# A change to a kernel

A Trainium2 kernel in Tile for eight cores. Each change is traced through the code before it is run; then its result is given, and at the end why.

## The inputs

From the reference program:

~~~python
kernel_name = 'mk_adaln_d1_jaxref_r8_61d2ea'
~~~

The reference program's inputs, by name, type and shape, before any split over the cores:

~~~text
L0_attn_x: bfloat16 [4, 512, 128]
L0_attn_Wd_q_w: bfloat16 [128, 64]
L0_attn_Wd_q_b: bfloat16 [64]
L0_attn_Wu_q_w: bfloat16 [64, 128]
L0_attn_Wu_q_b: bfloat16 [128]
L0_attn_Wq_r_w: bfloat16 [64, 128]
L0_attn_Wq_r_b: bfloat16 [128]
L0_attn_Wk_r_w: bfloat16 [128, 128]
L0_attn_Wk_r_b: bfloat16 [128]
L0_attn_Wd_kv_w: bfloat16 [128, 64]
L0_attn_Wd_kv_b: bfloat16 [64]
L0_attn_Wu_k_w: bfloat16 [64, 128]
L0_attn_Wu_k_b: bfloat16 [128]
L0_attn_Wu_v_w: bfloat16 [64, 128]
L0_attn_Wu_v_b: bfloat16 [128]
L0_attn_Wo_w: bfloat16 [128, 128]
L0_attn_Wo_b: bfloat16 [128]
L0_ffn_Wg: bfloat16 [128, 8]
L0_ffn_W1: bfloat16 [8, 128, 512]
L0_ffn_b1: bfloat16 [8, 512]
L0_ffn_W2: bfloat16 [8, 512, 128]
L0_ffn_b2: bfloat16 [8, 128]
L0_c: bfloat16 [4, 128]
L0_wmod: bfloat16 [128, 768]
~~~

## The kernel

This version passes the check below.

~~~python
from contextlib import ExitStack
import numpy as np
import concourse.bass as bass
from concourse import mybir
F32, BF, F16, I32 = mybir.dt.float32, mybir.dt.bfloat16, mybir.dt.float16, mybir.dt.int32
ALU = mybir.AluOpType
ACT = mybir.ActivationFunctionType
AX = mybir.AxisListType
GROUP = [list(range(8))]
D, S, NQ, H, HD, E, FF = 128, 512, 256, 16, 8, 8, 512
TOPK = 512
NT = 64
SLACK = 0.125
SAFE = 80.0
BIAS_MM = {1, 2, 3, 5}
WARM1, WARM2 = 9, 0
def input_shard_spec():
    return {"L0_attn_x": (("core_a", "core_b"), None, None), "L0_c": (("core_a", "core_b"), None)}
def _consts():
    import ml_dtypes
    p = np.arange(128)
    hb = (p[:, None] // 8 == p[None, :] // 8).astype(float)
    oz = np.zeros((128, 4, 32))
    for r in range(4):
        oz[:, r, 8 * r : 8 * r + 8] = 1
    c16 = np.concatenate([hb, oz.reshape(128, 128)], 1).astype(np.float16)
    rmask = ((p[:, None] // 8) % 4 == np.arange(4)[None]).astype(np.float32)
    hmask = (p[:, None] // 8 == np.arange(16)[None]).astype(np.float32)
    c32 = np.concatenate([rmask, hmask], 1).astype(np.float32)
    pos = np.arange(S, dtype=np.float32)
    ang = pos * np.float32(1.0 / 64)
    cs, sn = np.cos(ang), np.sin(ang)
    rope = np.stack([cs - 1, cs - 1, -sn, sn])
    rope = rope.astype(np.float32)
    rope = np.ascontiguousarray(rope.reshape(4, 2, 128, 2).transpose(0, 1, 3, 2)).reshape(4, S)
    sel = np.zeros((4, 32))
    sel[0, 0] = sel[1, 1] = sel[2, 0] = sel[3, 1] = 1
    iota = np.repeat(np.arange(1, NT + 1)[:, None], 8, 1).reshape(1, -1)
    iota = np.broadcast_to(iota, (128, NT * 8)).astype(ml_dtypes.bfloat16)
    return c16, c32, rope, sel.astype(np.float16), iota
def kernel(tc, ins, outs):
    nc = tc.nc
    pe, act, dve, pool, sp = nc.tensor, nc.scalar, nc.vector, nc.gpsimd, nc.sync
    A = {k[len("L0_") :]: v for k, v in ins.items()}
    out = outs[0]
    c16_h, c32_h, rope_h, sel_h, iota_h = _consts()
    c16_d = nc.inline_tensor(c16_h, name="k_c16")
    c32_d = nc.inline_tensor(c32_h, name="k_c32")
    rope_d = nc.inline_tensor(rope_h, name="k_rope")
    sel_d = nc.inline_tensor(sel_h, name="k_sel")
    iota_d = nc.inline_tensor(iota_h, name="k_iota")
    row = lambda ap: ap[:].rearrange("(o n) -> o n", o=1)
    with ExitStack() as es:
        sb = es.enter_context(tc.sbuf_pool(name="sb", bufs=1))
        def T(shape, dt, name):
            return sb.tile(shape, dt, name=name)
        region = ExitStack()
        region.enter_context(tc.manual_schedule())
        col = lambda ap: ap[:].rearrange("(n o) -> n o", o=1)
        xt = T([128, 4, 128], BF, "xt")
        sp.dma_start(out=xt[:].rearrange("p (h n) d -> p h n d", h=2), in_=A["attn_x"][0].rearrange("(h p n) d -> p h n d", p=128, n=2))
        act.preload_act_table_set("natural_log_exp_and_others")
        wmod = T([128, 768], BF, "wmod")
        act.dma_start(out=wmod[:], in_=A["wmod"][:, :])
        wq2 = T([64, 2, 128], BF, "wq2")
        act.dma_start(out=wq2[:, 1, :], in_=A["attn_Wu_q_w"][:, :])
        ident = T([128, 128], F16, "ident")
        pool.memset(ident[:], 0.0)
        pool.affine_select(out=ident[:], in_=ident[:], pattern=[[-1, 128]], compare_op=ALU.not_equal, fill=1.0, base=0, channel_multiplier=1)
        b1w = T([128, 3, FF], BF, "b1w")
        ccol = T([128, 1], BF, "ccol")
        bdc = T([128, 1], BF, "bdc")
        bcol = T([128, 4], BF, "bcol")
        with nc.allow_non_contiguous_dma(reason="single columns"):
            pool.dma_start(out=ccol[:], in_=A["c"][:, :].rearrange("o d -> d o"))
            pool.dma_start(out=bdc[0:64, :], in_=col(A["attn_Wd_q_b"]))
            for i, k in enumerate(("Wq_r_b", "Wu_q_b", "Wu_v_b", "Wk_r_b")):
                pool.dma_start(out=bcol[:, i : i + 1], in_=col(A["attn_" + k]))
                if i == 1:
                    pool.dma_start(out=bdc[64:128, :], in_=col(A["attn_Wd_kv_b"]))
        wd = T([128, 128], BF, "wd")
        sp.dma_start(out=wd[:, 0:64], in_=A["attn_Wd_q_w"][:, :])
        sp.dma_start(out=wd[:, 64:128], in_=A["attn_Wd_kv_w"][:, :])
        wkv = T([128, 2, 128], BF, "wkv")
        sp.dma_start(out=wkv[64:128, 0, :], in_=A["attn_Wu_k_w"][:, :])
        wkr = T([128, 128], BF, "wkr")
        sp.dma_start(out=wkr[:], in_=A["attn_Wk_r_w"][:, :])
        sp.dma_start(out=wq2[:, 0, :], in_=A["attn_Wq_r_w"][:, :])
        sp.dma_start(out=wkv[64:128, 1, :], in_=A["attn_Wu_v_w"][:, :])
        c32 = T([128, 20], F32, "c32")
        sp.dma_start(out=c32[:], in_=c32_d[:, :])
        rmask, hmask = c32[:, 0:4], c32[:, 4:20]
        c16 = T([128, 256], F16, "c16")
        sp.dma_start(out=c16[:], in_=c16_d[:, :])
        hb, oz = c16[:, 0:128], c16[:, 128:256]
        rope = T([4, S], F32, "rope")
        sp.dma_start(out=rope[:], in_=rope_d[:, :])
        sel = T([4, 32], F16, "sel")
        sp.dma_start(out=sel[:], in_=sel_d[:, :])
        wo = T([128, 128], BF, "wo")
        sp.dma_start(out=wo[:], in_=A["attn_Wo_w"][:, :])
        bo = T([1, 128], BF, "bo")
        sp.dma_start(out=bo[:], in_=row(A["attn_Wo_b"]))
        w1 = T([128, E, FF], BF, "w1")
        w2 = T([128, E, 4, 128], BF, "w2")
        for i in range(2):
            e = slice(4 * i, 4 * i + 4)
            sp.dma_start(out=w2[:, e], in_=A["ffn_W2"][e].rearrange("e (c p) h -> p e c h", p=128))
        b1r = T([32, 128], BF, "b1r")
        sp.dma_start(out=b1r[:], in_=A["ffn_b1"][:, :].rearrange("e (c f) -> (e c) f", f=128))
        for i in range(2):
            e = slice(4 * i, 4 * i + 4)
            sp.dma_start(out=w1[:, e, :], in_=A["ffn_W1"][e].rearrange("e d f -> d e f"))
        wg = T([128, E], BF, "wg")
        sp.dma_start(out=wg[:], in_=A["ffn_Wg"][:, :])
        b2 = T([E, 128], BF, "b2")
        sp.dma_start(out=b2[:], in_=A["ffn_b2"][:, :])
        iota = T([128, NT, 8], BF, "iota")
        sp.dma_start(out=iota[:].rearrange("p a b -> p (a b)"), in_=iota_d[:, :])
        pid_pool = nc.gpsimd.partition_id()
        off_pool = nc.gpsimd.snap((pid_pool % 2) * NQ)
        nhalf_pool = nc.gpsimd.snap((pid_pool % 2) * 2)
        xof = T([128, 2, 128], F32, "xof")
        ones16 = T([128, 128], F16, "ones16")
        dve.memset(ones16[:], 1.0)
        eps = T([128, 1], F32, "eps")
        dve.memset(eps[:], 1e-5)
        onesb = T([128, 256], BF, "onesb")
        dve.memset(onesb[:], 1.0)
        brw = T([128, 3, 128], BF, "brw")
        dve.memset(brw[:, 0, :], 1.0078125 / TOPK / NT)
        dve.memset(brw[:, 1, :], -1.359375 / 2048 / NT)
        dve.memset(brw[:, 2, :], 1.359375 / 2048)
        vz = T([128, 4, H, 32], F16, "vz")
        KT = T([128, S], F16, "KT")
        QM = T([128, 4, NQ], F16, "QM")
        KT0 = T([32, S], F16, "KT0")
        QM0 = T([32, NQ], F16, "QM0")
        modc = T([128, 4], F32, "modc")
        gab = T([128, 2, 128], F16, "gab")
        wog = T([128, 128], F16, "wog")
        bog = T([1, 128], F16, "bog")
        b2g = T([E, 128], F16, "b2g")
        w2g = T([128, E, 4, 128], F16, "w2g")
        b1c = T([128, 32], F32, "b1c")
        flag = T([1, 1], I32, "flag")
        attnT = T([128, NQ], F16, "attnT")
        MM = dict(skip_group_check=True)
        bq = T([128, 1], F32, "bq")
        bvc = T([128, 1], F16, "bvc")
        zbs = T([128, 1], F16, "zbs")
        sa16 = T([128, 1], F16, "sa16")
        zk = T([128, 4], F16, "zk")
        z4 = T([128, 4], F16, "z4")
        ropeq = T([4, NQ], F32, "ropeq")
        scc = T([128, 128], F16, "scc")
        hT = T([128, S], F16, "hT")
        wkc = T([128, 128], F16, "wkc")
        wqc = T([128, 132], F16, "wqc")
        wvc = T([128, 128], F16, "wvc")
        sq = T([128, S + NQ], BF, "sq")
        qf = T([128, NQ], F16, "qf")
        attn = ExitStack()
        pA = attn.enter_context(tc.psum_pool(name="pA", bufs=1))
        nd = pA.tile([128, 512], F32, name="nd")
        aux = pA.tile([128, 512], F32, name="aux")
        num, den = nd[:, 0:NQ], nd[:, NQ : 2 * NQ]
        pools = {}
        ppool = attn.enter_context(tc.sbuf_pool(name="pp", bufs=5))
        SC = lambda g: (pools["p1"] if g % 2 else pA).tile([128, 1536], F32, name="sc")
        units = [(4 * j + r, half) for r in (1, 2, 3, 0) for half in range(2) for j in (1, 2, 3, 0)]
        groups = [units[i : i + 3] for i in range(0, len(units), 3)]
        first = set()
        def scores(g):
            us, sc = groups[g], SC(g)
            for t in range(2):
                for i, (h, half) in enumerate(us):
                    j, r = h // 4, h % 4
                    kt = 2 * half + t
                    kk, qq = (KT[32 * j : 32 * j + 32], QM[32 * j : 32 * j + 32, r, :]) if h else (KT0, QM0[:])
                    pe.matmul(sc[:, 512 * i + 256 * t : 512 * i + 256 * t + 256], lhsT=kk[:, 128 * kt : 128 * kt + 128], rhs=qq, start=True, stop=True, tile_position=(32 * j, 0), **MM)
            return sc
        pts, pss = {}, {}
        def exps(g, sc):
            w = 512 * len(groups[g])
            pt = ppool.tile([128, 1536], BF, name="pt")
            act.activation(pt[:, 0:w], sc[:, 0:w], ACT.Exp, scale=1.0 / 12)
            pts[g] = pt
        def sums(g):
            n = len(groups[g])
            ps = ppool.tile([128, 3, NQ], BF, name="ps")
            pv = pts[g][:, 0 : 512 * n].rearrange("p (i t q) -> p i t q", i=n, t=2)
            dve.tensor_tensor(ps[:, 0:n, :], pv[:, :, 0, :], pv[:, :, 1, :], ALU.add)
            pss[g] = ps
        def values(b):
            for k, which in ((0, 0), (1, 0), (0, 1)):
                for u in range(4 * b, 4 * b + 4):
                    (h, half), (g, i) = units[u], divmod(u, 3)
                    j, r = h // 4, h % 4
                    kt = 2 * half + k
                    st_ = j not in first
                    first.add(j)
                    lhsT, rhs, dst = (vz[:, kt, h, :], pts[g][:, 512 * i + 256 * k : 512 * i + 256 * k + 256], num) if which == 0 else (oz[:, 32 * r : 32 * r + 32], pss[g][:, i, :], den)
                    pe.matmul(dst[32 * j : 32 * j + 32, :], lhsT=lhsT, rhs=rhs, start=st_, stop=b == 7, tile_position=(0, 32 * j), **MM)
        with tc.psum_pool(name="p0", bufs=1) as p0:
            pid_pe = nc.tensor.partition_id()
            off_pe = nc.tensor.snap((pid_pe % 2) * NQ)
            B = [p0.tile([128, 512], F32, name=f"B{i}") for i in range(3)]
            wdp, wqp, wkp, wvp = B[0][:, 0:128], B[0][:, 256:388], aux[:, 256:384], nd[:, 256:384]
            modp, bqp, zbp, bvp = B[1][:, 0:4], B[1][:, 8:9], B[1][:, 9:10], nd[:, 384:385]
            htp = [nd[:, 0:256], B[2][:, 0:256]]
            ktp, qtp, vp = [B[2][:, 0:256], nd[:, 0:256]], aux[:, 0:256], aux
            pe.matmul(B[0][:, 400:401], lhsT=ident[:], rhs=ident[:, 0:1], start=True, stop=True, **MM)
            sce = T([128, 1], F32, "sce")
            act.activation(sce[:], ccol[:], ACT.Exp, scale=-1.0)
            st = T([128, 4, 6], F32, "st")
            mv = T([128, 4, 2], F32, "mv")
            scr = T([128, 1], F32, "scr")
            ccf = T([128, 1], F32, "ccf")
            sc1 = T([128, 1], F16, "sc1")
            agg = lambda n: dve.bn_aggr(mv[:, n, :], st[:, n, :])
            dve.bn_stats(st[:, 0, :], xt[:, 0, :])
            dve.bn_stats(st[:, 1, :], xt[:, 1, :])
            agg(0)
            dve.bn_stats(st[:, 2, :], xt[:, 2, :])
            agg(1)
            dve.bn_stats(st[:, 3, :], xt[:, 3, :])
            agg(2)
            dve.tensor_copy(ccf[:], ccol[:])
            agg(3)
            dve.tensor_scalar(sce[:], sce[:], 1.0, None, ALU.add)
            pe.matmul(wdp, lhsT=wd[:], rhs=ident[:], start=True, stop=True, **MM)
            wdT = T([128, 128], F16, "wdT")
            lnv = T([128, 4], F32, "lnv")
            act.activation(lnv[:], mv[:, :, 1], ACT.Ln, bias=eps[:], scale=1.0)
            rs = T([128, 4], F32, "rs")
            act.activation(rs[:], lnv[:], ACT.Exp, scale=-0.5)
            act.activation(wdT[:], wdp, ACT.Copy)
            dve.reciprocal(scr[:], sce[:])
            dve.tensor_scalar(sc1[:], ccf[:], scr[:], None, ALU.mult)
            xn = T([128, 4, 128], F16, "xn")
            def norm(n):
                dve.tensor_scalar(xn[:, n, :], xt[:, n, :], mv[:, n, 0:1], rs[:, n : n + 1], ALU.subtract, ALU.mult)
                pe.matmul(htp[n // 2][:, 128 * (n % 2) : 128 * (n % 2) + 128], lhsT=xn[:, n, :], rhs=ident[:], start=True, stop=True, **MM)
            for i, j in enumerate((0, 1, 3, 4)):
                pe.matmul(modp[:, i : i + 1], lhsT=wmod[:, 128 * j : 128 * j + 128], rhs=sc1[:], start=True, stop=i % 2 == 0, **MM)
                if i % 2:
                    pe.matmul(modp[:, i : i + 1], lhsT=ident[:], rhs=ones16[:, 0:1], start=False, stop=True, **MM)
            norm(2)
            norm(3)
            dve.tensor_copy(modc[:], modp)
            pe.matmul(wkp, lhsT=wdT[64:128, :], rhs=wkv[64:128, 0, :], start=True, stop=False, **MM)
            pe.matmul(wkp, lhsT=ident[:], rhs=wkr[:], start=False, stop=True, **MM)
            act.activation(wkc[:], wkp, ACT.Copy)
            norm(0)
            norm(1)
            act.activation(hT[:, 256:512], htp[1], ACT.Copy, scale=modc[:, 1:2])
            for i in range(2):
                pe.matmul(wqp[:, 0:128], lhsT=wdT[0:64, :], rhs=wq2[:, i, :], start=i == 0, stop=i == 1, **MM)
            dve.tensor_copy(sa16[:], modc[:, 0:1])
            dve.tensor_scalar(hT[:, 0:256], htp[0], modc[:, 1:2], None, ALU.mult)
            for o, c in ((128, slice(0, 2)), (130, slice(1, 2)), (131, slice(0, 1))):
                pe.matmul(wqp[:, o : o + c.stop - c.start], lhsT=wdT[0:64, :], rhs=wq2[:, 0, c], start=True, stop=True, **MM)
            act.activation(wqc[:], wqp, ACT.Copy)
            pool.memset(vz[:], 0.0)
            pool.tensor_copy(xof[:], xt[:, bass.ds(nhalf_pool, 2), :])
            for z, w in ((zk, wkr), (z4, ident)):
                pool.tensor_copy(z[:, 0:2], w[:, 0:2])
                pool.tensor_copy(z[:, 2:3], w[:, 1:2])
                pool.tensor_copy(z[:, 3:4], w[:, 0:1])
            pool.tensor_copy(ropeq[:], rope[:, bass.ds(off_pool, NQ)])
            qown = hT[:, bass.ds(off_pe, NQ)]
            pe.matmul(ktp[1], lhsT=wkc[:], rhs=hT[:, 256:512], start=True, stop=True, **MM)
            pe.matmul(bqp, lhsT=wqc[:, 0:128], rhs=sa16[:], start=True, stop=False, **MM)
            for i in range(2):
                pe.matmul(bqp, lhsT=wq2[:, i, :], rhs=bdc[0:64, :], start=False, stop=False, **MM)
            for i in range(2):
                pe.matmul(bqp, lhsT=ident[:], rhs=bcol[:, i : i + 1], start=False, stop=i == 1, **MM)
            pe.matmul(zbp, lhsT=wq2[:, 0, :], rhs=bdc[0:64, :], start=True, stop=False, **MM)
            pe.matmul(zbp, lhsT=ident[:], rhs=bcol[:, 0:1], start=False, stop=True, **MM)
            pe.matmul(ktp[0], lhsT=wkc[:], rhs=hT[:, 0:256], start=True, stop=True, **MM)
            pe.matmul(qtp, lhsT=wqc[:, 0:128], rhs=qown, start=True, stop=True, **MM)
            dve.tensor_copy(bq[:], bqp)
            act.activation(KT[:, 0:256], ktp[0], ACT.Copy)
            act.activation(KT[:, 256:512], ktp[1], ACT.Copy)
            dve.tensor_scalar(QM[:, 1, :], qtp, bq[:], rmask[:, 1:2], ALU.add, ALU.mult)
            sc0 = scores(0)
            exps(0, sc0)
            dve.tensor_copy(zbs[:], zbp)
            dve.tensor_scalar(qf[:], qtp, bq[:], None, ALU.add)
            for r in (2, 3, 0):
                pool.tensor_scalar(QM[:, r, :], qf[:], rmask[:, r : r + 1], None, ALU.mult)
        with attn, tc.psum_pool(name="p1", bufs=1) as p1:
            pools["p1"] = p1
            scs = [sc0, scores(1)]
            dve.tensor_scalar(scc[:], ones16[:], ccf[:], scr[:], ALU.mult, ALU.mult)
            pe.matmul(wvp, lhsT=wdT[64:128, :], rhs=wkv[64:128, 1, :], start=True, stop=True, **MM)
            dve.tensor_copy(wvc[:], wvp)
            pe.matmul(bvp, lhsT=wkv[64:128, 1, :], rhs=bdc[64:128, :], start=True, stop=False, **MM)
            pe.matmul(bvp, lhsT=ident[:], rhs=bcol[:, 2:3], start=False, stop=False, **MM)
            pe.matmul(bvp, lhsT=wvc[:], rhs=sa16[:], start=False, stop=True, **MM)
            dve.tensor_copy(bvc[:], bvp)
            for n in range(4):
                pe.matmul(vp[:, 128 * n : 128 * n + 128], lhsT=hT[:, 128 * n : 128 * n + 128], rhs=wvc[:], start=True, stop=True, **MM)
            for n in range(4):
                vzn = vz[:, n].rearrange("p h m -> p (h m)")
                vzv = bass.AP(vzn.tensor, vzn.offset, [list(vzn.ap[0]), [128, 4], [40, 4], [1, 8]])
                dve.tensor_copy(vzv, vp[:, 128 * n : 128 * n + 128].rearrange("p (j r d) -> p j r d", j=4, r=4))
            zt = T([4, S + NQ], F16, "zt")
            zb = T([4, 2], F32, "zb")
            nm = T([128, 2], F32, "nm")
            bad = T([128, 1], BF, "bad")
            bof = T([1, 128], F32, "bof")
            gm = T([128, 256], F32, "gm")
            gs = T([128, 256], F32, "gs")
            gr = T([128, 256], F32, "gr")
            def rope_zk():
                for i, (w, z) in enumerate(((wqc[:, 128:132], zbs[:]), (zk[:], bcol[:, 3:4]))):
                    pe.matmul(nd[0:4, i : i + 1], lhsT=z4[:], rhs=z, start=True, stop=False, **MM)
                    pe.matmul(nd[0:4, i : i + 1], lhsT=w, rhs=sa16[:], start=False, stop=True, **MM)
                pe.matmul(aux[0:4, :], lhsT=zk[:], rhs=hT[:], start=True, stop=True, **MM)
                dve.tensor_copy(zb[:], nd[0:4, 0:2])
                dve.scalar_tensor_tensor(zt[:, 0:S], aux[0:4, :], zb[:, 1:2], rope[:], ALU.add, ALU.mult)
            def rope_zq():
                pe.matmul(aux[0:4, 0:NQ], lhsT=wqc[:, 128:132], rhs=qown, start=True, stop=True, **MM)
                dve.scalar_tensor_tensor(zt[:, S:], aux[0:4, 0:NQ], zb[:, 0:1], ropeq[:], ALU.add, ALU.mult)
            def rope_k():
                pe.matmul(aux[0:32, :], lhsT=sel[:], rhs=zt[:, 0:S], start=True, stop=True, **MM)
                dve.tensor_tensor(KT0[:], aux[0:32, :], KT[0:32, :], ALU.add)
            def rope_q():
                pe.matmul(aux[0:32, 0:NQ], lhsT=sel[:], rhs=zt[:, S:], start=True, stop=True, **MM)
                dve.tensor_tensor(QM0[:], aux[0:32, 0:NQ], QM[0:32, 0, :], ALU.add)
            def squares():
                pool.tensor_tensor(sq[:, 0:S], KT[:], KT[:], ALU.mult)
                pool.tensor_tensor(sq[:, S:], qf[:], qf[:], ALU.mult)
            def squares0():
                pool.tensor_tensor(sq[0:8, 0:S], KT0[0:8, :], KT0[0:8, :], ALU.mult)
                pool.tensor_tensor(sq[0:8, S:], QM0[0:8, :], QM0[0:8, :], ALU.mult)
            def norm_k():
                pe.matmul(aux[:], lhsT=hb, rhs=sq[:, 0:S], start=True, stop=True, **MM)
                dve.reduce_max(nm[:, 0:1], aux[:], axis=AX.X)
            def norm_q():
                pe.matmul(aux[:, 0:NQ], lhsT=hb, rhs=sq[:, S:], start=True, stop=True, **MM)
                dve.reduce_max(nm[:, 1:2], aux[:, 0:NQ], axis=AX.X)
                dve.tensor_scalar(bad[:], nm[:, 0:1], nm[:, 1:2], float((12 * SAFE) ** 2), ALU.mult, ALU.is_ge)
            def guard():
                pe.matmul(aux[:, 0:1], lhsT=ones16[:], rhs=bad[:], start=True, stop=True, **MM)
                dve.tensor_copy(flag[:], aux[0:1, 0:1])
            def gates():
                for i, j in enumerate((2, 5)):
                    pe.matmul(aux[:, 128 * i : 128 * i + 128], lhsT=scc[:], rhs=wmod[:, 128 * j : 128 * j + 128], start=True, stop=True, **MM)
                dve.tensor_copy(gr[:], aux[:, 0:256])
                pool.tensor_scalar(gs[:], gr[:], 0.0, 2.0, ALU.is_ge, ALU.mult)
                pool.tensor_scalar(gs[:], gs[:], -1.0, None, ALU.add)
                pool.tensor_tensor(gm[:], gs[:], gr[:], ALU.mult)
                pool.tensor_scalar(gm[:], gm[:], 0.25, None, ALU.max)
                pool.tensor_tensor(gab[:].rearrange("p a b -> p (a b)"), gs[:], gm[:], ALU.mult)
            def zero_b1():
                pool.memset(b1w[:], 0.0)
                sp.dma_start(out=b1w[0:1], in_=A["ffn_b1"][0:3, :].rearrange("e (o f) -> o e f", o=1))
            def fold_o():
                pe.matmul(aux[0:1, 0:128], lhsT=bvc[:], rhs=wo[:], start=True, stop=True, **MM)
                dve.tensor_tensor(bof[:], aux[0:1, 0:128], bo[:], ALU.add)
                pool.tensor_tensor(wog[:], wo[:], gab[:, 0, :], ALU.mult)
                pool.tensor_tensor(bog[:], bof[:], gab[0:1, 0, :], ALU.mult)
            def fold_b1():
                pe.matmul(aux[:, 0:32], lhsT=b1r[:], rhs=ident[0:32, 0:32], start=True, stop=True, **MM)
                dve.tensor_copy(b1c[:], aux[:, 0:32])
            def fold_w2(e):
                pool.tensor_tensor(w2g[:, e], w2[:, e], gab[:, 1:2, :].to_broadcast([128, 4, 128]), ALU.mult)
            def fold_b2():
                pool.tensor_tensor(b2g[:], b2[:], gab[0:E, 1, :], ALU.mult)
            w2f = [lambda e=e: fold_w2(e) for e in range(E)]
            extra = [[squares, gates], [rope_zk], [rope_zq], [rope_k], [rope_q, squares0], [w2f[0], w2f[1], zero_b1, fold_b1], [norm_k], [norm_q], [guard], [fold_o, fold_b2, w2f[2], w2f[3], w2f[4]], [w2f[5], w2f[6], w2f[7]]]
            after = {2: 0, 3: 1, 4: 2, 6: 3, 7: 4, 8: 5, 10: 6}
            for g, us in enumerate(groups):
                if g:
                    exps(g, scs[g])
                if g in after:
                    values(after[g])
                for f in extra[g]:
                    f()
                if g + 2 < len(groups):
                    scs.append(scores(g + 2))
                sums(g)
            values(7)
            dum = SC(0)
            def warm(n, dst=dum):
                for _ in range(n):
                    pe.matmul(dst[:, 0:256], lhsT=ident[:], rhs=hT[:, 0:256], start=True, stop=True, **MM)
            x1p = aux[:, 0:NQ]
            for n in range(2):
                pe.matmul(x1p[:, 128 * n : 128 * n + 128], lhsT=onesb[0:1, 0:128], rhs=bog[:], start=n == 0, stop=False, **MM)
            warm(4)
            dens = T([128, NQ], F32, "dens")
            for n in range(2):
                q = slice(128 * n, 128 * n + 128)
                act.activation(dens[:, q], den[:, q], ACT.Ln)
            for n in range(2):
                q = slice(128 * n, 128 * n + 128)
                act.activation(dens[:, q], dens[:, q], ACT.Exp, scale=-1.0)
                dve.tensor_tensor(attnT[:, q], num[:, q], dens[:, q], ALU.mult)
            fl = nc.values_load(flag[0:1, 0:1], min_val=0, max_val=256)
            with tc.If(fl > 0):
                with tc.sbuf_pool(name="sp3", bufs=1) as s3:
                    ps = SC(1)
                    sps, sc3, num3, den3 = ps[:, 0:512], ps[:, 512:768], ps[:, 1024:1280], ps[:, 1280:1536]
                    dve.tensor_copy(KT[0:8, :], KT0[0:8, :])
                    dve.tensor_copy(QM[0:32, 0, :], QM0[:])
                    qall = s3.tile([128, NQ], F16, name="qall")
                    dve.tensor_tensor(qall[:], QM[:, 0, :], QM[:, 1, :], ALU.add)
                    dve.tensor_tensor(qall[:], qall[:], QM[:, 2, :], ALU.add)
                    dve.tensor_tensor(qall[:], qall[:], QM[:, 3, :], ALU.add)
                    vt = s3.tile([128, 4, 128], F16, name="vt")
                    for n in range(4):
                        vzn = vz[:, n].rearrange("p h m -> p (h m)")
                        vzv = bass.AP(vzn.tensor, vzn.offset, [list(vzn.ap[0]), [128, 4], [40, 4], [1, 8]])
                        dve.tensor_copy(vt[:, n, :].rearrange("p (j r d) -> p j r d", j=4, r=4), vzv)
                    hcol = s3.tile([128, 1], F32, name="hcol")
                    mx = s3.tile([128, 2], F32, name="mx")
                    mh = s3.tile([128, 2, 128], BF, name="mh")
                    qh = s3.tile([128, NQ], F16, name="qh")
                    pt3 = s3.tile([128, NQ], BF, name="pt3")
                    rd3 = s3.tile([128, NQ], F32, name="rd3")
                    dve.memset(attnT[:], 0.0)
                    with tc.For_i(0, H, 1) as h:
                        dve.tensor_copy(hcol[:], hmask[:, bass.ds(h, 1)])
                        dve.tensor_scalar(qh[:], qall[:], hcol[:], None, ALU.mult)
                        for qt in range(2):
                            pe.matmul(sps, lhsT=qh[:, 128 * qt : 128 * qt + 128], rhs=KT[:], start=True, stop=True, **MM)
                            dve.reduce_max(mx[:, qt : qt + 1], sps, axis=AX.X)
                            dve.tensor_scalar(mh[:, qt, :], ident[:], mx[:, qt : qt + 1], -1.0, ALU.mult, ALU.mult)
                        for kt in range(4):
                            for qt in range(2):
                                q = slice(128 * qt, 128 * qt + 128)
                                pe.matmul(sc3[:, q], lhsT=KT[:, 128 * kt : 128 * kt + 128], rhs=qh[:, q], start=True, stop=False, **MM)
                                pe.matmul(sc3[:, q], lhsT=ones16[:], rhs=mh[:, qt, :], start=False, stop=True, **MM)
                            act.activation(pt3[:], sc3, ACT.Exp, scale=1.0 / 12)
                            pe.matmul(num3, lhsT=vt[:, kt, :], rhs=pt3[:], start=kt == 0, stop=kt == 3, **MM)
                            pe.matmul(den3, lhsT=ones16[:], rhs=pt3[:], start=False, stop=kt == 3, **MM)
                        dve.reciprocal(rd3[:], den3)
                        dve.scalar_tensor_tensor(rd3[:], num3, hcol[:], rd3[:], ALU.mult, ALU.mult)
                        dve.tensor_tensor(attnT[:], attnT[:], rd3[:], ALU.add)
            for n in range(2):
                q = slice(128 * n, 128 * n + 128)
                pe.matmul(x1p[:, q], lhsT=attnT[:, q], rhs=wog[:], start=False, stop=True, **MM)
            x1 = T([128, 2, 128], F32, "x1")
            dve.tensor_tensor(x1[:].rearrange("p n d -> p (n d)"), x1p, xof[:].rearrange("p n d -> p (n d)"), ALU.add)
            warm(WARM1)
        with tc.psum_pool(name="p4", bufs=1) as p4:
            HP = lambda shape, dt=F32: p4.tile(shape, dt, name="hp", bufs=3)
            MS = lambda shape: p4.tile(shape, F32, name="ms", bufs=1)
            ypb = [p4.tile([128, 512], F32, name=f"yp{i}") for i in range(4)]
            yp = lambda e, n: ypb[(0, 0, 1, 1, 2, 2, 3, 0)[e]][:, 256 * ((0, 1, 0, 1, 0, 1, 0, 0)[e]) + 128 * n : 256 * ((0, 1, 0, 1, 0, 1, 0, 0)[e]) + 128 * n + 128]
            st2 = T([128, 2, 6], F32, "st2")
            mv2 = T([128, 2, 2], F32, "mv2")
            for n in range(2):
                dve.bn_stats(st2[:, n, :], x1[:, n, :])
            for n in range(2):
                dve.bn_aggr(mv2[:, n, :], st2[:, n, :])
            ln2 = T([128, 2], F32, "ln2")
            act.activation(ln2[:], mv2[:, :, 1], ACT.Ln, bias=eps[:], scale=1.0)
            rs2 = T([128, 2], F32, "rs2")
            act.activation(rs2[:], ln2[:], ACT.Exp, scale=-0.5)
            xn2 = T([128, 2, 128], F16, "xn2")
            h2 = T([128, NQ], F16, "h2")
            wm = MS([128, 256])
            warm(WARM2, wm)
            h2p = [HP([128, 128]) for _ in range(2)]
            lgp = HP([128, 2, E])
            for n in range(2):
                dve.tensor_scalar(xn2[:, n, :], x1[:, n, :], mv2[:, n, 0:1], rs2[:, n : n + 1], ALU.subtract, ALU.mult)
                pe.matmul(h2p[n][:], lhsT=xn2[:, n, :], rhs=ident[:], start=True, stop=True, **MM)
            warm(2, wm)
            for n in range(2):
                q = slice(128 * n, 128 * n + 128)
                dve.tensor_scalar(h2[:, q], h2p[n][:], modc[:, 3:4], modc[:, 2:3], ALU.mult, ALU.add)
                pe.matmul(lgp[:, n, :], lhsT=h2[:, q], rhs=wg[:], start=True, stop=True, **MM)
            lg = T([128, E, 2], F32, "lg")
            dve.tensor_copy(lg[:], lgp[:].rearrange("p n e -> p e n"))
            lx = T([128, 8, 2], F32, "lx")
            with tc.collective(replica_groups=GROUP, shared_outs=[lx[:]], sems=1) as cc:
                (recv,) = cc.sems
                cc.remote_dma_broadcast_einops(lx[:], lg[:], remote_sem=recv, rearrange="R p S n -> S p R n")
                cc.wait_inc(recv, 16, acquire=[lx[:]])
            gt = T([128, E, 2], F32, "gt")
            mk = T([128, 8, 2], F32, "mk")
            msk = T([128, 8, 2], F32, "msk")
            rr = [T([128, 16], F32, f"rr{i}") for i in range(3)]
            db = [T([128, 16], BF, f"db{i}") for i in range(3)]
            nn = [T([128, 1], F32, f"nn{i}") for i in range(3)]
            lxf = lx[:].rearrange("p r n -> p (r n)")
            def bracket():
                pn = T([128, 2], BF, "pn")
                scrap = T([128, 16], F32, "scrap")
                dve.tensor_scalar(scrap[:], lxf, 1e-20, 0.0, ALU.max, ALU.add, accum_out=pn[:, 0:1])
                dve.tensor_scalar(scrap[:], lxf, 0.0, 0.0, ALU.min, ALU.add, accum_out=pn[:, 1:2])
                br = MS([128, 2])
                pe.matmul(br[:, 0:1], lhsT=brw[:, 0, :], rhs=pn[:, 0:1], start=True, stop=False, **MM)
                pe.matmul(br[:, 0:1], lhsT=brw[:, 1, :], rhs=pn[:, 1:2], start=False, stop=True, **MM)
                pe.matmul(br[:, 1:2], lhsT=brw[:, 2, :], rhs=pn[:, 1:2], start=True, stop=True, **MM)
                rw = T([128, 1], F32, "rw")
                dve.reciprocal(rw[:], br[:, 0:1])
                dve.tensor_scalar(rr[0][:], lxf, br[:, 1:2], rw[:], ALU.subtract, ALU.mult)
                dve.tensor_scalar(db[0][:], rr[0][:], -1.0, float(NT), ALU.max, ALU.min)
            def search(it, hook=None):
                cnt = MS([128, NT])
                for v0 in (0, 8):
                    ind = T([128, NT, 8], BF, f"ind{v0}")
                    dve.tensor_tensor(ind[:], db[it][:, v0 : v0 + 8].unsqueeze(1).to_broadcast([128, NT, 8]), iota[:], ALU.is_ge)
                    for v in range(8):
                        pe.matmul(cnt[:], lhsT=ones16[:], rhs=ind[:, :, v], start=(v0 + v == 0), stop=(v0 + v == 15), **MM)
                if hook:
                    hook()
                junk = T([128, NT], F32, "junk")
                off = -SLACK if it < 2 else 0.0
                dve.tensor_scalar(junk[:], cnt[:], float(TOPK) - 0.5, off, ALU.is_ge, ALU.add, accum_out=nn[it][:])
                if it < 2:
                    s = NT / (1.0 + SLACK)
                    dve.tensor_scalar(db[it + 1][:], rr[it][:], nn[it][:], s, ALU.subtract, ALU.mult)
                else:
                    dve.tensor_scalar(msk[:].rearrange("p r n -> p (r n)"), db[2][:], nn[2][:], None, ALU.is_ge)
            def refine(it):
                s = NT / (1.0 + SLACK)
                dve.tensor_scalar(rr[it + 1][:], rr[it][:], nn[it][:], s, ALU.subtract, ALU.mult)
            def gate_act():
                act.activation(gt[:], lg[:], ACT.Tanh, scale=0.5)
            def gate_dve():
                dve.tensor_scalar(gt[:], gt[:], 0.5, 0.5, ALU.mult, ALU.add)
            hids = {}
            def w1mm(k):
                e, c2 = k // 2, k % 2
                if c2 == 0:
                    hids[e] = hpool.tile([128, 4, NQ], BF, name="hid")
                hp = HP([128, 2, NQ])
                bm = k in BIAS_MM
                for t in range(2):
                    c = 2 * c2 + t
                    if bm:
                        pe.matmul(hp[:, t, :], lhsT=b1w[:, e, 128 * c : 128 * c + 128], rhs=onesb[:], start=True, stop=False, **MM)
                    pe.matmul(hp[:, t, :], lhsT=w1[:, e, 128 * c : 128 * c + 128], rhs=h2[:], start=not bm, stop=True, **MM)
                if bm:
                    act.activation(hids[e][:, 2 * c2 : 2 * c2 + 2, :], hp[:], ACT.Gelu)
                else:
                    for t in range(2):
                        c = 2 * c2 + t
                        act.activation(hids[e][:, c, :], hp[:, t, :], ACT.Gelu, bias=b1c[:, 4 * e + c : 4 * e + c + 1])
            def w2mm(e):
                for n in range(2):
                    for c in range(4):
                        pe.matmul(yp(e, n), lhsT=hids[e][:, c, 128 * n : 128 * n + 128], rhs=w2g[:, e, c, :], start=(n == 0 and c == 0 and e in (0, 2, 4, 6, 7)), stop=c == 3, **MM)
            acc = T([128, 2, 128], F32, "acc")
            ob = T([128, 2, 128], BF, "ob")
            wt = T([128, E, 2], F32, "wt")
            wt16 = T([128, 2, E], F16, "wt16")
            wtT = T([E, NQ], F16, "wtT")
            def exchange():
                with tc.collective(replica_groups=GROUP, shared_outs=[mk[:]], sems=1) as cc:
                    (recv,) = cc.sems
                    cc.remote_dma_broadcast_einops(mk[:], msk[:], remote_sem=recv, rearrange="R p S n -> S p R n")
                    cc.wait_inc(recv, 16, acquire=[mk[:]])
                dve.tensor_tensor(wt[:], mk[:], gt[:], ALU.mult)
                dve.tensor_copy(wt16[:], wt[:].rearrange("p e n -> p n e"))
            def combine(e):
                for n in range(2):
                    dve.scalar_tensor_tensor(ob[:, n, :] if e == E - 1 else acc[:, n, :], yp(e, n), wt[:, e, n : n + 1], x1[:, n, :] if e == 4 else acc[:, n, :], ALU.mult, ALU.add)
            ye = [T([128, 512], F16, f"ye{i}") for i in range(2)]
            dg = [T([128, 128], F16, f"dg{i}") for i in range(8)]
            def early(i):
                dve.tensor_copy(ye[i][:], ypb[i][:])
            def weights():
                for i in range(8):
                    e, n = i // 2, i % 2
                    (dve if i < 6 else pool).tensor_scalar(dg[i][:], ident[:], wt[:, e, n : n + 1], None, ALU.mult)
            fb = {}
            def bias2a():
                fb["a"] = bp = MS([128, 512])
                for n in range(2):
                    pe.matmul(bp[0:E, 256 + 128 * n : 384 + 128 * n], lhsT=wt16[:, n, :], rhs=ident[:], start=n == 0, stop=True, **MM)
                dve.tensor_copy(wtT[:], bp[0:E, 256:512])
            def bias2b():
                bp = MS([128, 512])
                for n in range(2):
                    o = bp[:, 128 * n : 128 * n + 128]
                    pe.matmul(o, lhsT=wtT[:, 128 * n : 128 * n + 128], rhs=b2g[:], start=n == 0, stop=False, **MM)
                    for e in range(4):
                        pe.matmul(o, lhsT=dg[2 * e + n][:], rhs=ye[e // 2][:, 256 * (e % 2) + 128 * n : 256 * (e % 2) + 128 * n + 128], start=False, stop=e == 3, **MM)
                dve.tensor_tensor(acc[:].rearrange("p n d -> p (n d)"), acc[:].rearrange("p n d -> p (n d)"), bp[:, 0:256], ALU.add)
            hpool = es.enter_context(tc.sbuf_pool(name="hp", bufs=3))
            pre = {6: [gate_act, lambda: search(0), lambda: refine(0), gate_dve], 9: [lambda: search(1, lambda: early(0)), lambda: refine(1)], 14: [bias2a]}
            mid = {3: [bracket], 11: [lambda: search(2, lambda: early(1)), exchange, weights]}
            w1mm(0)
            w1mm(1)
            w1mm(2)
            for k in range(3, 16):
                for f in pre.get(k, []):
                    f()
                w1mm(k)
                for f in mid.get(k, []):
                    f()
                if k % 2 == 1:
                    w2mm((k - 3) // 2)
            combine(4)
            combine(5)
            bias2b()
            combine(6)
            w2mm(7)
            combine(7)
            og = T([128, 8, 256], BF, "og")
            dst = out[:, :, :].rearrange("b s d -> (b s) d").rearrange("(r p n) d -> p r (n d)", p=128, n=2)
            hv = [slice(0, 64), slice(64, 128)]
            with tc.collective(replica_groups=GROUP, shared_outs=[og[:]], sems=2) as cc:
                for i, h in enumerate(hv):
                    cc.remote_dma_broadcast_einops(og[h], ob[h].rearrange("p n d -> p (n d)"), remote_sem=cc.sems[i], repeat="R p f -> S p R f")
                for i, h in enumerate(hv):
                    cc.wait_inc(cc.sems[i], 16, acquire=[og[h]])
                    sp.dma_start(out=dst[h], in_=og[h])
        region.close()
~~~

## The check

Each version is built for the chip and then run in the instruction-level simulator with its race detector on. The run must end, and the outputs must be finite and agree with the reference within bounds. A version can fail by a data race, a semaphore race, a deadlock, NaN or inf, wrong values, a read of memory that it has not written, or a refusal by the build. The simulator fills memory that was never written with NaN and refuses most reads of bytes that still belong to an earlier tile. Tile gives a tile its slot at its first write; tiles of one tag take their slots in the order in which the code first writes them, while other ready work may be reordered; a deadlock over slots is found when the kernel is built.

## Change 1, to the kernel above

~~~diff
--- before.py
+++ after.py
@@ -147,6 +147,7 @@
         attnT = T([128, NQ], F16, "attnT")
         MM = dict(skip_group_check=True)
         bq = T([128, 1], F32, "bq")
+        gr = T([128, 256], F32, "gr")
         bvc = T([128, 1], F16, "bvc")
         zbs = T([128, 1], F16, "zbs")
         sa16 = T([128, 1], F16, "sa16")
@@ -192,8 +193,8 @@
             pv = pts[g][:, 0 : 512 * n].rearrange("p (i t q) -> p i t q", i=n, t=2)
             dve.tensor_tensor(ps[:, 0:n, :], pv[:, :, 0, :], pv[:, :, 1, :], ALU.add)
             pss[g] = ps
-        def values(b):
-            for k, which in ((0, 0), (1, 0), (0, 1)):
+        def values(b, part):
+            for k, which in (((0, 0), (1, 0)), ((0, 1),))[part]:
                 for u in range(4 * b, 4 * b + 4):
                     (h, half), (g, i) = units[u], divmod(u, 3)
                     j, r = h // 4, h % 4
@@ -217,6 +218,7 @@
             mv = T([128, 4, 2], F32, "mv")
             scr = T([128, 1], F32, "scr")
             ccf = T([128, 1], F32, "ccf")
+            scf = T([128, 1], F32, "scf")
             sc1 = T([128, 1], F16, "sc1")
             agg = lambda n: dve.bn_aggr(mv[:, n, :], st[:, n, :])
             dve.bn_stats(st[:, 0, :], xt[:, 0, :])
@@ -237,7 +239,9 @@
             act.activation(rs[:], lnv[:], ACT.Exp, scale=-0.5)
             act.activation(wdT[:], wdp, ACT.Copy)
             dve.reciprocal(scr[:], sce[:])
-            dve.tensor_scalar(sc1[:], ccf[:], scr[:], None, ALU.mult)
+            dve.tensor_scalar(scf[:], ccf[:], scr[:], None, ALU.mult)
+            dve.tensor_copy(sc1[:], scf[:])
+            act.activation(scc[:], ones16[:], ACT.Copy, scale=scf[:])
             xn = T([128, 4, 128], F16, "xn")
             def norm(n):
                 dve.tensor_scalar(xn[:, n, :], xt[:, n, :], mv[:, n, 0:1], rs[:, n : n + 1], ALU.subtract, ALU.mult)
@@ -252,12 +256,15 @@
             pe.matmul(wkp, lhsT=wdT[64:128, :], rhs=wkv[64:128, 0, :], start=True, stop=False, **MM)
             pe.matmul(wkp, lhsT=ident[:], rhs=wkr[:], start=False, stop=True, **MM)
             act.activation(wkc[:], wkp, ACT.Copy)
+            for i, j in enumerate((2, 5)):
+                pe.matmul(aux[:, 128 * i : 128 * i + 128], lhsT=scc[:], rhs=wmod[:, 128 * j : 128 * j + 128], start=True, stop=True, **MM)
             norm(0)
             norm(1)
             act.activation(hT[:, 256:512], htp[1], ACT.Copy, scale=modc[:, 1:2])
             for i in range(2):
                 pe.matmul(wqp[:, 0:128], lhsT=wdT[0:64, :], rhs=wq2[:, i, :], start=i == 0, stop=i == 1, **MM)
             dve.tensor_copy(sa16[:], modc[:, 0:1])
+            dve.tensor_copy(gr[:], aux[:, 0:256])
             dve.tensor_scalar(hT[:, 0:256], htp[0], modc[:, 1:2], None, ALU.mult)
             for o, c in ((128, slice(0, 2)), (130, slice(1, 2)), (131, slice(0, 1))):
                 pe.matmul(wqp[:, o : o + c.stop - c.start], lhsT=wdT[0:64, :], rhs=wq2[:, 0, c], start=True, stop=True, **MM)
@@ -270,16 +277,16 @@
                 pool.tensor_copy(z[:, 3:4], w[:, 0:1])
             pool.tensor_copy(ropeq[:], rope[:, bass.ds(off_pool, NQ)])
             qown = hT[:, bass.ds(off_pe, NQ)]
+            for i in range(2):
+                pe.matmul(bqp, lhsT=wq2[:, i, :], rhs=bdc[0:64, :], start=i == 0, stop=False, **MM)
+            for i in range(2):
+                pe.matmul(bqp, lhsT=ident[:], rhs=bcol[:, i : i + 1], start=False, stop=False, **MM)
             pe.matmul(ktp[1], lhsT=wkc[:], rhs=hT[:, 256:512], start=True, stop=True, **MM)
-            pe.matmul(bqp, lhsT=wqc[:, 0:128], rhs=sa16[:], start=True, stop=False, **MM)
-            for i in range(2):
-                pe.matmul(bqp, lhsT=wq2[:, i, :], rhs=bdc[0:64, :], start=False, stop=False, **MM)
-            for i in range(2):
-                pe.matmul(bqp, lhsT=ident[:], rhs=bcol[:, i : i + 1], start=False, stop=i == 1, **MM)
+            pe.matmul(ktp[0], lhsT=wkc[:], rhs=hT[:, 0:256], start=True, stop=True, **MM)
+            pe.matmul(bqp, lhsT=wqc[:, 0:128], rhs=sa16[:], start=False, stop=True, **MM)
+            pe.matmul(qtp, lhsT=wqc[:, 0:128], rhs=qown, start=True, stop=True, **MM)
             pe.matmul(zbp, lhsT=wq2[:, 0, :], rhs=bdc[0:64, :], start=True, stop=False, **MM)
             pe.matmul(zbp, lhsT=ident[:], rhs=bcol[:, 0:1], start=False, stop=True, **MM)
-            pe.matmul(ktp[0], lhsT=wkc[:], rhs=hT[:, 0:256], start=True, stop=True, **MM)
-            pe.matmul(qtp, lhsT=wqc[:, 0:128], rhs=qown, start=True, stop=True, **MM)
             dve.tensor_copy(bq[:], bqp)
             act.activation(KT[:, 0:256], ktp[0], ACT.Copy)
             act.activation(KT[:, 256:512], ktp[1], ACT.Copy)
@@ -293,7 +300,6 @@
         with attn, tc.psum_pool(name="p1", bufs=1) as p1:
             pools["p1"] = p1
             scs = [sc0, scores(1)]
-            dve.tensor_scalar(scc[:], ones16[:], ccf[:], scr[:], ALU.mult, ALU.mult)
             pe.matmul(wvp, lhsT=wdT[64:128, :], rhs=wkv[64:128, 1, :], start=True, stop=True, **MM)
             dve.tensor_copy(wvc[:], wvp)
             pe.matmul(bvp, lhsT=wkv[64:128, 1, :], rhs=bdc[64:128, :], start=True, stop=False, **MM)
@@ -313,7 +319,6 @@
             bof = T([1, 128], F32, "bof")
             gm = T([128, 256], F32, "gm")
             gs = T([128, 256], F32, "gs")
-            gr = T([128, 256], F32, "gr")
             def rope_zk():
                 for i, (w, z) in enumerate(((wqc[:, 128:132], zbs[:]), (zk[:], bcol[:, 3:4]))):
                     pe.matmul(nd[0:4, i : i + 1], lhsT=z4[:], rhs=z, start=True, stop=False, **MM)
@@ -347,9 +352,6 @@
                 pe.matmul(aux[:, 0:1], lhsT=ones16[:], rhs=bad[:], start=True, stop=True, **MM)
                 dve.tensor_copy(flag[:], aux[0:1, 0:1])
             def gates():
-                for i, j in enumerate((2, 5)):
-                    pe.matmul(aux[:, 128 * i : 128 * i + 128], lhsT=scc[:], rhs=wmod[:, 128 * j : 128 * j + 128], start=True, stop=True, **MM)
-                dve.tensor_copy(gr[:], aux[:, 0:256])
                 pool.tensor_scalar(gs[:], gr[:], 0.0, 2.0, ALU.is_ge, ALU.mult)
                 pool.tensor_scalar(gs[:], gs[:], -1.0, None, ALU.add)
                 pool.tensor_tensor(gm[:], gs[:], gr[:], ALU.mult)
@@ -373,33 +375,24 @@
             w2f = [lambda e=e: fold_w2(e) for e in range(E)]
             extra = [[squares, gates], [rope_zk], [rope_zq], [rope_k], [rope_q, squares0], [w2f[0], w2f[1], zero_b1, fold_b1], [norm_k], [norm_q], [guard], [fold_o, fold_b2, w2f[2], w2f[3], w2f[4]], [w2f[5], w2f[6], w2f[7]]]
             after = {2: 0, 3: 1, 4: 2, 6: 3, 7: 4, 8: 5, 10: 6}
+            pend = []
             for g, us in enumerate(groups):
                 if g:
                     exps(g, scs[g])
+                    sums(g - 1)
+                while pend:
+                    values(pend.pop(), 1)
                 if g in after:
-                    values(after[g])
+                    values(after[g], 0)
+                    pend.append(after[g])
                 for f in extra[g]:
                     f()
                 if g + 2 < len(groups):
                     scs.append(scores(g + 2))
-                sums(g)
-            values(7)
-            dum = SC(0)
-            def warm(n, dst=dum):
-                for _ in range(n):
-                    pe.matmul(dst[:, 0:256], lhsT=ident[:], rhs=hT[:, 0:256], start=True, stop=True, **MM)
-            x1p = aux[:, 0:NQ]
-            for n in range(2):
-                pe.matmul(x1p[:, 128 * n : 128 * n + 128], lhsT=onesb[0:1, 0:128], rhs=bog[:], start=n == 0, stop=False, **MM)
-            warm(4)
-            dens = T([128, NQ], F32, "dens")
-            for n in range(2):
-                q = slice(128 * n, 128 * n + 128)
-                act.activation(dens[:, q], den[:, q], ACT.Ln)
-            for n in range(2):
-                q = slice(128 * n, 128 * n + 128)
-                act.activation(dens[:, q], dens[:, q], ACT.Exp, scale=-1.0)
-                dve.tensor_tensor(attnT[:, q], num[:, q], dens[:, q], ALU.mult)
+            values(6, 1)
+            sums(10)
+            values(7, 0)
+            values(7, 1)
             fl = nc.values_load(flag[0:1, 0:1], min_val=0, max_val=256)
             with tc.If(fl > 0):
                 with tc.sbuf_pool(name="sp3", bufs=1) as s3:
@@ -422,7 +415,8 @@
                     qh = s3.tile([128, NQ], F16, name="qh")
                     pt3 = s3.tile([128, NQ], BF, name="pt3")
                     rd3 = s3.tile([128, NQ], F32, name="rd3")
-                    dve.memset(attnT[:], 0.0)
+                    acc3 = s3.tile([128, NQ], F32, name="acc3")
+                    dve.memset(acc3[:], 0.0)
                     with tc.For_i(0, H, 1) as h:
                         dve.tensor_copy(hcol[:], hmask[:, bass.ds(h, 1)])
                         dve.tensor_scalar(qh[:], qall[:], hcol[:], None, ALU.mult)
@@ -440,7 +434,20 @@
                             pe.matmul(den3, lhsT=ones16[:], rhs=pt3[:], start=False, stop=kt == 3, **MM)
                         dve.reciprocal(rd3[:], den3)
                         dve.scalar_tensor_tensor(rd3[:], num3, hcol[:], rd3[:], ALU.mult, ALU.mult)
-                        dve.tensor_tensor(attnT[:], attnT[:], rd3[:], ALU.add)
+                        dve.tensor_tensor(acc3[:], acc3[:], rd3[:], ALU.add)
+                    dve.tensor_copy(num, acc3[:])
+                    dve.memset(den, 1.0)
+            dum = SC(0)
+            def warm(n, dst=dum):
+                for _ in range(n):
+                    pe.matmul(dst[:, 0:256], lhsT=ident[:], rhs=hT[:, 0:256], start=True, stop=True, **MM)
+            x1p = aux[:, 0:NQ]
+            for n in range(2):
+                pe.matmul(x1p[:, 128 * n : 128 * n + 128], lhsT=onesb[0:1, 0:128], rhs=bog[:], start=n == 0, stop=False, **MM)
+            warm(4)
+            dens = T([128, NQ], F32, "dens")
+            dve.reciprocal(dens[:], den)
+            dve.tensor_tensor(attnT[:], num, dens[:], ALU.mult)
             for n in range(2):
                 q = slice(128 * n, 128 * n + 128)
                 pe.matmul(x1p[:, q], lhsT=attnT[:, q], rhs=wog[:], start=False, stop=True, **MM)
@@ -503,15 +510,15 @@
                 dve.reciprocal(rw[:], br[:, 0:1])
                 dve.tensor_scalar(rr[0][:], lxf, br[:, 1:2], rw[:], ALU.subtract, ALU.mult)
                 dve.tensor_scalar(db[0][:], rr[0][:], -1.0, float(NT), ALU.max, ALU.min)
-            def search(it, hook=None):
+            def search(it, *hooks):
                 cnt = MS([128, NT])
                 for v0 in (0, 8):
                     ind = T([128, NT, 8], BF, f"ind{v0}")
                     dve.tensor_tensor(ind[:], db[it][:, v0 : v0 + 8].unsqueeze(1).to_broadcast([128, NT, 8]), iota[:], ALU.is_ge)
                     for v in range(8):
                         pe.matmul(cnt[:], lhsT=ones16[:], rhs=ind[:, :, v], start=(v0 + v == 0), stop=(v0 + v == 15), **MM)
-                if hook:
-                    hook()
+                for f in hooks:
+                    f()
                 junk = T([128, NT], F32, "junk")
                 off = -SLACK if it < 2 else 0.0
                 dve.tensor_scalar(junk[:], cnt[:], float(TOPK) - 0.5, off, ALU.is_ge, ALU.add, accum_out=nn[it][:])
@@ -587,8 +594,8 @@
                         pe.matmul(o, lhsT=dg[2 * e + n][:], rhs=ye[e // 2][:, 256 * (e % 2) + 128 * n : 256 * (e % 2) + 128 * n + 128], start=False, stop=e == 3, **MM)
                 dve.tensor_tensor(acc[:].rearrange("p n d -> p (n d)"), acc[:].rearrange("p n d -> p (n d)"), bp[:, 0:256], ALU.add)
             hpool = es.enter_context(tc.sbuf_pool(name="hp", bufs=3))
-            pre = {6: [gate_act, lambda: search(0), lambda: refine(0), gate_dve], 9: [lambda: search(1, lambda: early(0)), lambda: refine(1)], 14: [bias2a]}
-            mid = {3: [bracket], 11: [lambda: search(2, lambda: early(1)), exchange, weights]}
+            pre = {6: [gate_act, lambda: search(0)], 9: [lambda: search(1, lambda: refine(0), lambda: early(0))], 14: [bias2a]}
+            mid = {3: [bracket], 11: [lambda: search(2, lambda: refine(1), gate_dve, lambda: early(1)), exchange, weights]}
             w1mm(0)
             w1mm(1)
             w1mm(2)
@@ -602,8 +609,8 @@
                     w2mm((k - 3) // 2)
             combine(4)
             combine(5)
+            combine(6)
             bias2b()
-            combine(6)
             w2mm(7)
             combine(7)
             og = T([128, 8, 256], BF, "og")
~~~

### Trace

1. Hunks in order.
 - `gr` is declared earlier under the same name and shape.
 - `values` gets `part`: 0 is the two num passes, 1 is the den pass, both in bank `nd`.
 - `scf` [128,1] F32 is new. `sc1` becomes a copy of it, and `scc` moves to ScalarE with `scale=scf[:]`.
 - The gate matmuls into `aux[:, 0:256]` and the `gr` copy move into the p0 phase.
 - The `bqp` group is reordered around the `ktp` and `qtp` matmuls.
 - The late `scc` write, `gr` declaration and gate matmuls go.
 - The group loop is re-pipelined: `sums(g - 1)` follows `exps(g)`, and den passes go through `pend`.
 - The `If` moves ahead of `dum`, `x1p` and the division. It now writes `num` from a new `acc3`, and `den` as 1.
 - The division becomes a VectorE reciprocal and one multiply.
 - `search` takes several hooks; `refine` and `gate_dve` move into them.
 - `combine(6)` precedes `bias2b`.

2. `scf`/`scc`. Who writes `scf` before it is read? `dve.tensor_scalar(scf[:], ccf[:], scr[:], ...)` does, after `ccf` and `scr` are written. `ones16` was memset far above. A ScalarE Copy with a [128,1] scale is a form the Trainium skill's ScalarE page gives (scale as a pointer operand), and `hT[:, 256:512]` uses it too. The value is silu(c) broadcast in F16, as before. Queue cycle: ScalarE waits for `scf`, and VectorE needs only `sce` and `ccf` to make it, so no loop forms.

3. Gate matmuls in `aux`. The bank also holds `wkp = aux[:, 256:384]`. Does `start=True` on columns 0:256 damage `wkp`? Its group ended at `rhs=wkr[:], start=False, stop=True`; a start clears bits, not data, and `act.activation(wkc[:], wkp, ACT.Copy)` is the earlier reader. A PE write against that ScalarE read would be a collision in one bank, but Tile orders same-bank accesses of two engines, so the PE waits for `wkc`. ScalarE reaches `wkc` after `scc`, with no dependence on the gates: no cycle.

4. The next user of those columns is `qtp = aux[:, 0:256]`. `dve.tensor_copy(gr[:], aux[:, 0:256])` is written earlier, so the `qtp` matmul takes a WAR wait on it. VectorE order is `sa16`, `gr`, `hT[:, 0:256]`; the gate matmuls precede `norm(0)` on PE, so `gr` can be served before `htp[0]` is wanted. `gates()` on GpSimd then reads only SBUF `gr`.

5. `bqp = B[1][:, 8:9]`. New order: start with `wq2` at i=0, then i=1, two `bcol` terms, `ktp[1]` (B[2]), `ktp[0]` (nd), then `wqc` with stop. Is there another start in B[1] while this group is open? `modp` is earlier and already copied to `modc`; `zbp` starts after the stop. The group holds the same five terms, so `bq` is unchanged. The start clears `modp`'s bits only, and nothing accumulates there again.
 `ktp[0]` overwrites `htp[0]` in `nd` after `hT[:, 0:256]` has read it, which its own operand forces.

6. Group loop. 32 units make 11 groups, the last of 2. Batches use these groups: b0 0,1; b1 1,2; b2 2,3; b3 4,5; b4 5,6; b5 6,7; b6 8,9; b7 9,10. Part 0 runs at g = 2,3,4,6,7,8,10 for b0 to b6, when each needed `pts` exists (b0 at g=2 has 0,1; b6 at g=10 has 8,9).
 Part 1 pops at the next trip: g = 3,4,5,7,8,9, then `values(6, 1)` after the loop. At trip 3, `sums(2)` is done and b0 needs ps 0,1. At trip 9, b5 needs 6,7. After the loop b6 needs 8,9, and `sums(9)` ran at trip 10. b7 needs 9,10, and `sums(10)` precedes it. Every batch gets both parts exactly once; the 6 left in `pend` is never popped again.

7. Slots, five each. `pt` 5 at trip 5 needs `pt` 0 free: `sums(0)` is at trip 1 and b0 part 0 at trip 2. `pt` 9 needs `pt` 4: `sums(4)` at trip 5, b3 at trip 6. `pt` 10 needs `pt` 5: `sums(5)` at trip 6, b3 and b4 at 6 and 7.
 `ps` 5, written at trip 6, needs `ps` 0, last read at trip 3. `ps` 9 at trip 10 needs `ps` 4, read at trip 7. `ps` 10 after the loop needs `ps` 5, read at trip 8. All last readers stand before the reusing write, so no slot cycle.
 For `sc`, `scores(g + 2)` still follows `exps(g)`.

8. PSUM bits in `nd`. b0's first four units are j = 1,2,3,0, so each quadrant gets one start in part 0, clearing stale bits over the whole bank there, `wvp` columns included. Does anything start in `nd` between that and den's first write at trip 3? `rope_zk` writes `nd[0:4, ...]` with starts, but in `extra[1]`, at trip 1. Den's first matmuls therefore overwrite and later ones add.

9. The `If` move. `ps = SC(1)` takes p1's slot after group 9's scores, read by `exps(9)`. `dum = SC(0)` later takes pA's slot after group 10's. Inside, `acc3` is memset before the loop and added to in F32. `dve.tensor_copy(num, acc3[:])` and `dve.memset(den, 1.0)` are 4-byte VectorE writes to PSUM, which are legal. All PE writes to `nd` end at `values(7, 1)`, before the branch. Taken or not, `num` and `den` are defined when read after it. `acc3` adds 1 KiB and `scf` a few bytes.

10. Division. `dve.reciprocal(dens[:], den)` has one PSUM input. `attnT = num * dens` has one PSUM and one SBUF input, inside the limit of one PSUM tensor per VectorE instruction. When the branch runs, den = 1 gives `attnT = acc3`. `x1p` opens with `start=n == 0` after `guard` has been read through `flag`; `aux` is not touched between that and the closing matmuls.

11. Searches. `search(1)` writes `db[2]` from `rr[1]` after the hooks; its first hook `refine(0)` writes `rr[1]` from `rr[0]` and `nn[0]`, both ready since `search(0)`. `rr[2]` from `refine(1)` has no reader. `gate_dve` runs in `search(2)`, before `exchange` multiplies by `gt`; `gate_act` is still at k=6. `early(0)` at k=9 follows `w2mm(1)` at k=5, and `early(1)` at k=11 follows `w2mm(3)` at k=9. No hook takes an `ms` tile, so `cnt` keeps its slot.

12. Tail. `w2mm(6)` is issued at k=15, so `combine(6)` has its data; it and `bias2b` only swap addends into `acc`. `w2mm(7)` reuses `ypb[0]` after `early(0)` and stays before `combine(7)`.

13. Weighing. No step left a fault. The riskiest new access is the branch overwriting `num`/`den` in PSUM before the shared division; it closes because `values(7, 1)` stands before `tc.If` and the reciprocal after it, with Tile ordering both edges. Next is den's delayed first write, closed by `rope_zk` sitting at trip 1. The forecast is a pass.

Verdict before the run: it passes the check (chance of passing: 88 in 100).

### Result

The version passed the check.

## Why change 1 passed

A near version read memory that it had not written, or went out of bounds:

~~~text
concourse.bass_interp.WorkerFailure: Worker process crashed during simulation: 1 (exit code 1), 2 (exit code 1), 3 (exit code 1), 4 (exit code 1), 5 (exit code 1), 6 (exit code 1), 7 (exit code 1), 8 (exit code 1)
Worker 1 raised RuntimeError: Attempt to read data for sbuf tensor scf_222 (id: 68) accessed memory that's uninitialized
(The other workers' errors are in this exception's `raised`, and on stderr.)
~~~

From that version to this one:

~~~diff
--- before.py
+++ after.py
@@ -239,8 +239,8 @@
             act.activation(rs[:], lnv[:], ACT.Exp, scale=-0.5)
             act.activation(wdT[:], wdp, ACT.Copy)
-            act.activation(scc[:], ones16[:], ACT.Copy, scale=scf[:])
             dve.reciprocal(scr[:], sce[:])
             dve.tensor_scalar(scf[:], ccf[:], scr[:], None, ALU.mult)
             dve.tensor_copy(sc1[:], scf[:])
+            act.activation(scc[:], ones16[:], ACT.Copy, scale=scf[:])
             xn = T([128, 4, 128], F16, "xn")
             def norm(n):
~~~

The place most easily broken is the new read of `scf`. The diff moves `scc` to ScalarE as `act.activation(scc[:], ones16[:], ACT.Copy, scale=scf[:])`, so a [128,1] tile that did not exist before becomes a ScalarE operand. Its only writer is `dve.tensor_scalar(scf[:], ccf[:], scr[:], None, ALU.mult)`, on VectorE.

Dependencies follow from the order in which the code traces the accesses. A read traced after the write waits for it; a read traced before it has no producer, and the later write can only become an overwrite that waits for that read. In this version the writer stands two lines above the read, so the cross-engine wait exists, and the gate matmuls with `lhsT=scc[:]` receive silu(c).

The near version differs only in having that `act.activation` line before `dve.reciprocal(scr[:], sce[:])`, hence before any write of `scf`. All eight workers crashed, and the one error printed, worker 1's, is "Attempt to read data for sbuf tensor scf_222 (id: 68) accessed memory that's uninitialized". `scf` has no other reader at that point, so the moved activation is the one reported.

The ordering rule rests on the code and the message. The Trainium skill supplies that engines run independently and that scale may be a pointer operand.

On a chip. No chip run of this version is shown, and a pass in the simulator leaves that open.

The trace in hindsight. Step 2 decided the case: it asked who writes `scf` before it is read, and named the `dve.tensor_scalar` line. The near run confirms that this was the right question, though the closing step ranked the branch's writes to `num` and `den` as the riskier access.

Step 5 is false on the banks: `ktp[0]` is `B[2][:, 0:256]` and `ktp[1]` is `nd[:, 0:256]`. So it is `ktp[1]` that overwrites `htp[0]`, and its operand `hT[:, 256:512]` does not force the read of `htp[0]` into `hT[:, 0:256]`; that read is written earlier, and Tile makes the overwrite wait for it. The other steps hold. Recounted: 32 units give 11 groups; batch 3 uses groups 4 and 5, batch 6 groups 8 and 9; the den passes run at trips 3, 4, 5, 7, 8, 9 and then after the loop.

The pass settles, for the simulator, the doubts over the `pend` order, the five slots of `pt` and `ps`, the late first write of den and the tail reorder. Whether it exercised the branch under `fl > 0` is not shown.

To carry over. When a change introduces an intermediate tile and moves its consumer to another engine, check that the tile's write stands above that consumer in the code, since the dependency is drawn from that order.
